# A change to a kernel

A Trainium2 kernel in Tile. Each change is traced through the code before it is run; then its result is given, and at the end why.

## The inputs

The reference program's inputs, by name, type and shape:

~~~text
L0_attn_x: float32 [8, 1024, 256]
L0_attn_Wq: float32 [16, 256, 64]
L0_attn_Wk: float32 [16, 256, 64]
L0_attn_Wv: float32 [16, 256, 64]
L0_attn_Wp: float32 [1024, 256]
L0_attn_bp: float32 [256]
L0_attn_rel_table: float32 [33, 16]
L0_ffn_W_r: float32 [256, 256]
L0_ffn_W_k: float32 [256, 256]
L0_ffn_W_v: float32 [256, 256]
L0_ffn_mu_r: float32 [256]
L0_ffn_mu_k: float32 [256]
~~~

## The kernel

This version passes the check below. Lines that stand in the diff are not repeated here, as marked.

~~~python
from contextlib import ExitStack
import concourse.bass as bass
import concourse.tile as tile
from concourse import mybir
from concourse.masks import make_identity
from concourse._compat import with_exitstack
F32 = mybir.dt.float32
AF = mybir.ActivationFunctionType
ALU = mybir.AluOpType
AX = mybir.AxisListType
PSUM = bass.MemoryType.PSUM
# ... lines 12 to 17 stand in the diff
    tc: tile.TileContext,
    x: bass.AP,
    Wq: bass.AP,
    Wk: bass.AP,
    Wv: bass.AP,
    Wp: bass.AP,
    bp: bass.AP,
    rel_table: bass.AP,
    W_r: bass.AP,
    W_k: bass.AP,
    W_v: bass.AP,
    mu_r: bass.AP,
    mu_k: bass.AP,
    out: bass.AP,
):
    nc = tc.nc
    B, T, C = x.shape
    H, _, D = Wq.shape
    P = 128
# ... lines 37 to 54 stand in the diff
    wvT = const.tile([P, NC, C], F32, name="wvT")
    bp_bc = const.tile([P, C], F32, name="bp_bc")
# ... lines 57 to 102 stand in the diff
        nc.vector.tensor_tensor(
            line[:, :, P : P + MAX_REL],
            tab[:, 1 : MAX_REL + 1, :].rearrange("p k h -> p h k"),
            tab[:, 0:1, :].rearrange("p k h -> p h k").to_broadcast([P, H, MAX_REL]),
# ... lines 107 to 402 stand in the diff
    "L0_attn_Wk",
    "L0_attn_Wv",
    "L0_attn_Wp",
    "L0_attn_bp",
    "L0_attn_rel_table",
    "L0_ffn_W_r",
    "L0_ffn_W_k",
    "L0_ffn_W_v",
    "L0_ffn_mu_r",
    "L0_ffn_mu_k",
]
_OUTS = [((8, 1024, 256), "float32")]
def kernel(**inputs):
    import numpy as _np
    import concourse.bacc as _bacc
    import concourse.tile as _tile
    from concourse import mybir as _mybir
    from concourse.bass_utils import run_bass_kernel_spmd as _run
    nc = _bacc.Bacc("TRN2", target_bir_lowering=False, num_devices=1)
    arrays, args = {}, []
    for name in _INS:
        a = _np.ascontiguousarray(inputs[name])
        arrays[f"in_{name}_dram"] = a
        args.append(nc.dram_tensor(f"in_{name}_dram", a.shape, _mybir.dt.from_np(a.dtype), kind="ExternalInput").ap())
    for i, (shape, dtype) in enumerate(_OUTS):
        dt = _mybir.dt.from_np(_np.dtype(dtype))
        args.append(nc.dram_tensor(f"out_{i}_dram", shape, dt, kind="ExternalOutput").ap())
    with _tile.TileContext(nc) as tc:
        tile_attn_ffn_block(tc, *args)
    r = _run(nc, [arrays], core_ids=[0])
    got = tuple(r.results[0][f"out_{i}_dram"] for i in range(len(_OUTS)))
    return got[0]
~~~

## The check

Each version is built for the chip and then run in the instruction-level simulator with its race detector on. The run must end, and the outputs must be finite and agree with the reference within bounds. A version can fail by a data race, a semaphore race, a deadlock, NaN or inf, wrong values, a read of memory that it has not written, or a refusal by the build. The simulator fills memory that was never written with NaN and refuses most reads of bytes that still belong to an earlier tile. Tile gives a tile its slot at its first write; tiles of one tag take their slots in the order in which the code first writes them, while other ready work may be reordered; a deadlock over slots is found when the kernel is built.

## Change 1, to the kernel above

~~~diff
--- before.py
+++ after.py
@@ -12,6 +12,7 @@
 EPS = 1e-5
 MAX_REL = 16
 MASKED = -1e30
+ORDER = (7, 1, 6, 0, 5, 3, 4, 2)
 @with_exitstack
 def tile_attn_ffn_block(
     ctx: ExitStack,
@@ -37,18 +38,19 @@
     NT = T // P
     NC = C // P
     NPAIR = H // 2
-    QB = 512
-    NQB = T // QB
-    TPB = QB // P
+    NCP = NT // 2
+    CT = 2 * P
+    HB = 512
     BW = P + MAX_REL
     WL = P - 1 + BW
+    QD = 32
+    NQ = P // QD
     QSCALE = D**-0.5
+    assert (NT, NC) == (8, 2)
     const = ctx.enter_context(tc.tile_pool(name="const", bufs=1))
+    ctx.enter_context(tc.manual_schedule())
     ident = const.tile([P, P], F32, name="ident")
     make_identity(nc, ident)
-    wq_sb = const.tile([P, NC, H * D], F32, name="wq_sb")
-    wk_sb = const.tile([P, NC, H * D], F32, name="wk_sb")
-    wv_sb = const.tile([P, NC, H * D], F32, name="wv_sb")
     wp_sb = const.tile([P, NPAIR, C], F32, name="wp_sb")
     wrT = const.tile([P, NC, C], F32, name="wrT")
     wkT = const.tile([P, NC, C], F32, name="wkT")
@@ -57,46 +59,80 @@
     mu = const.tile([P, 2, NC], F32, name="mu")
     onem = const.tile([P, 2, NC], F32, name="onem")
     bm = const.tile([P, H, BW], F32, name="bm")
-    mhalf = const.tile([P, NT], F32, name="mhalf")
+    mhalf = const.tile([P, 2], F32, name="mhalf")
     nc.gpsimd.memset(mhalf, -0.5)
-    big = ctx.enter_context(tc.tile_pool(name="big", bufs=1))
     dram = ctx.enter_context(tc.tile_pool(name="dram", bufs=1, space=bass.MemoryType.DRAM))
-    ps_s = ctx.enter_context(tc.tile_pool(name="ps_s", bufs=2, space=PSUM))
-    ps_t = ctx.enter_context(tc.tile_pool(name="ps_t", bufs=2, space=PSUM))
+    ps_l = ctx.enter_context(tc.tile_pool(name="ps_l", bufs=1, space=PSUM))
+    ps_h = ctx.enter_context(tc.tile_pool(name="ps_h", bufs=1, space=PSUM))
     ps_m = ctx.enter_context(tc.tile_pool(name="ps_m", bufs=2, space=PSUM))
-    n_evac = [0]
-    def evac(dst, src):
-        n_evac[0] += 1
-        if n_evac[0] % 2:
-            nc.vector.tensor_copy(dst, src)
-        else:
-            nc.scalar.copy(dst, src)
-    def load_x(b):
-        xb = big.tile([P, NT, C], F32, tag="xb", name=f"xb_{b}", bufs=2)
-        for g in range(NQB):
-            nc.sync.dma_start(
-                xb[:, g * TPB : (g + 1) * TPB, :],
-                x[b, g * QB : (g + 1) * QB, :].rearrange("(n p) c -> p n c", p=P),
+    small = ctx.enter_context(tc.tile_pool(name="small", bufs=4))
+    ins = ctx.enter_context(tc.tile_pool(name="ins", bufs=2))
+    acts = ctx.enter_context(tc.tile_pool(name="acts", bufs=2))
+    def pm_tile(name):
+        return ps_m.tile([P, HB], F32, tag="pm", name=name)
+    def load_rows(b, c, what):
+        t = ins.tile(
+            [P, 2, C], F32, tag=what, name=f"{what}_{b}_{c}", bufs=2 if what == "xin" else 1
+        )
+        nc.sync.dma_start(
+            t, x[b, c * CT : (c + 1) * CT, :].rearrange("(n p) c -> p n c", p=P)
+        )
+        return t
+    def load_weights(pr):
+        res = []
+        for name, w in (("wq", Wq), ("wk", Wk), ("wv", Wv)):
+            t = ins.tile([P, NC, P], F32, tag=name, name=f"{name}_{pr}")
+            for cc in range(NC):
+                nc.sync.dma_start(
+                    t[:, cc, :].rearrange("p (h d) -> p h d", d=D),
+                    w[2 * pr : 2 * pr + 2, cc * P : (cc + 1) * P, :].rearrange("h p d -> p h d"),
+                )
+            res.append(t)
+        return res
+    def norm_stats(src, what):
+        st = small.tile([P, 2, 6], F32, tag="st", name=f"st_{what}")
+        mv = small.tile([P, 2, 2], F32, tag="mv", name=f"mv_{what}")
+        for i in range(2):
+            nc.vector.bn_stats(st[:, i, :], src[:, i, :])
+            nc.vector.bn_aggr(mv[:, i, :], st[:, i, :])
+        ve = small.tile([P, 2], F32, tag="ve", name=f"ve_{what}")
+        nc.vector.tensor_scalar(ve, mv[:, :, 1], EPS, None, ALU.add)
+        rs = small.tile([P, 2], F32, tag="rs", name=f"rs_{what}")
+        nc.gpsimd.tensor_tensor(rs, ve, mhalf, ALU.pow)
+        nb = small.tile([P, 2], F32, tag="nb", name=f"nb_{what}")
+        nc.vector.scalar_tensor_tensor(nb, mv[:, :, 0], -1.0, rs, ALU.mult, ALU.mult)
+        return rs, nb
+    def normed(dst, src, rn):
+        rs, nb = rn
+        for i in range(2):
+            nc.gpsimd.tensor_scalar(
+                dst[:, i, :], src[:, i, :], rs[:, i : i + 1], nb[:, i : i + 1], ALU.mult, ALU.add
             )
-        return xb
-    xb_first = load_x(0)
-    for dst, src in ((wq_sb, Wq), (wk_sb, Wk), (wv_sb, Wv)):
-        for cc in range(NC):
-            nc.sync.dma_start(
-                dst[:, cc, :].rearrange("p (h d) -> p h d", d=D),
-                src[:, cc * P : (cc + 1) * P, :].rearrange("h p d -> p h d"),
-            )
-    nc.sync.dma_start(wp_sb, Wp.rearrange("(k p) c -> p k c", p=P))
-    nc.scalar.dma_start(bp_bc, bp.partition_broadcast(P))
-    for i, m in enumerate((mu_r, mu_k)):
-        nc.scalar.dma_start(mu[:, i, :], m.rearrange("(k p) -> p k", p=P))
-    nc.vector.tensor_scalar(onem, mu, -1.0, 1.0, ALU.mult, ALU.add)
+    def turned(dst, src, what):
+        pm = pm_tile(f"pm_t_{what}")
+        pmv = pm.rearrange("p (c t) -> p c t", c=NC)
+        for k in range(2):
+            for cc in range(NC):
+                nc.tensor.transpose(
+                    pmv[:, cc, k * P : (k + 1) * P], src[:, k, cc * P : (cc + 1) * P], ident
+                )
+        nc.scalar.copy(dst, pmv)
+    first_rows = [load_rows(0, c, "xin") for c in range(2)]
+    first_w = load_weights(0)
     with tc.tile_pool(name="prep", bufs=1) as prep:
         tab = prep.tile([P, MAX_REL + 1, H], F32, name="tab")
         nc.scalar.dma_start(
             tab.rearrange("p k h -> p (k h)"),
             rel_table[0 : MAX_REL + 1, :].rearrange("k h -> (k h)").partition_broadcast(P),
         )
+        raws = []
+        for src in (W_r, W_k, W_v):
+            raw = prep.tile([P, NC, C], F32, tag="raw", name="raw", bufs=3)
+            nc.scalar.dma_start(raw, src.rearrange("(k p) c -> p k c", p=P))
+            raws.append(raw)
+        nc.scalar.dma_start(bp_bc, bp.partition_broadcast(P))
+        for i, m in enumerate((mu_r, mu_k)):
+            nc.scalar.dma_start(mu[:, i, :], m.rearrange("(k p) -> p k", p=P))
         line = prep.tile([P, H, WL], F32, name="line")
         nc.gpsimd.memset(line[:, :, 0:P], 0.0)
         nc.gpsimd.memset(line[:, :, P + MAX_REL : WL], MASKED)
@@ -107,296 +143,394 @@
             ALU.subtract,
         )
         skew = dram.tile([P, H * WL], F32, name="skew")
-        nc.scalar.dma_start(skew, line.rearrange("p h w -> p (h w)"))
+        nc.sync.dma_start(skew, line.rearrange("p h w -> p (h w)"))
         moved = bass.AP(
             tensor=skew.tensor,
             offset=skew.offset + P - 1,
             ap=[[H * WL - 1, P], [WL, H], [1, BW]],
         )
-        nc.scalar.dma_start(bm, moved)
-        for src, dst in ((W_r, wrT), (W_k, wkT), (W_v, wvT)):
-            raw = prep.tile([P, NC, C], F32, tag="raw", name="raw", bufs=2)
-            nc.scalar.dma_start(raw, src.rearrange("(k p) c -> p k c", p=P))
+        nc.sync.dma_start(bm, moved)
+        nc.vector.tensor_scalar(onem, mu, -1.0, 1.0, ALU.mult, ALU.add)
+        for raw, dst, scale in zip(raws, (wrT, wkT, wvT), (1.0, 1.0, 0.5)):
+            pm = pm_tile("pm_w")
+            pmv = pm.rearrange("p (c t) -> p c t", c=NC)
             for cc in range(NC):
-                pt = ps_t.tile([P, QB], F32, tag="pt", name="pt_w")
                 for dd in range(NC):
                     nc.tensor.transpose(
-                        pt[:, dd * P : (dd + 1) * P], raw[:, dd, cc * P : (cc + 1) * P], ident
+                        pmv[:, cc, dd * P : (dd + 1) * P], raw[:, dd, cc * P : (cc + 1) * P], ident
                     )
-                evac(dst[:, cc, :], pt[:, :C])
-    acts = ctx.enter_context(tc.tile_pool(name="acts", bufs=2))
-    small = ctx.enter_context(tc.tile_pool(name="small", bufs=4))
-    def norm_stats(src, n, what):
-        st = small.tile([P, n, 6], F32, tag=f"st{n}", name=f"st_{what}")
-        mv = small.tile([P, n, 2], F32, tag=f"mv{n}", name=f"mv_{what}")
-        for i in range(n):
-            nc.vector.bn_stats(st[:, i, :], src[:, i, :])
-            nc.vector.bn_aggr(mv[:, i, :], st[:, i, :])
-        ve = small.tile([P, n], F32, tag=f"ve{n}", name=f"ve_{what}")
-        nc.vector.tensor_scalar(ve, mv[:, :, 1], EPS, None, ALU.add)
-        rs = small.tile([P, n], F32, tag=f"rs{n}", name=f"rs_{what}")
-        nc.gpsimd.tensor_tensor(rs, ve, mhalf[:, :n], ALU.pow)
-        return mv, rs
-    def normed(dst, src, mv, rs, i):
-        nc.vector.tensor_scalar(
-            dst, src, mv[:, i, 0:1], rs[:, i : i + 1], ALU.subtract, ALU.mult
-        )
-    def transposed(src, dst, off, i0, mv, rs, what):
-        for i in range(i0, i0 + TPB, 2):
-            pt = ps_t.tile([P, QB], F32, tag="pt", name=f"pt_{what}_{i}")
-            ptv = pt.rearrange("p (c t) -> p c t", c=NC)
-            for k in range(2):
-                xn = acts.tile([P, C], F32, tag="xn", name=f"xn_{what}_{i + k}")
-                normed(xn, src[:, i + k, :], mv, rs, i + k - i0)
+            nc.scalar.mul(dst, pmv, scale)
+    nc.sync.dma_start(wp_sb, Wp.rearrange("(k p) c -> p k c", p=P))
+    turnp = ctx.enter_context(tc.tile_pool(name="turnp", bufs=1))
+    turn_l = turnp.tile([P, NT, NQ, 2, 2, QD], F32, name="turn_l")
+    nc.vector.memset(turn_l[:, NT - 1, :, 0, :, :], 0.0)
+    turn_h = turnp.tile([P, NT // 2, NQ, 2, 2, QD], F32, name="turn_h")
+    nc.vector.memset(turn_h[:, 1, :, 0, :, :], 0.0)
+    nc.vector.memset(turn_h[:, 3, :, 0, :, :], 0.0)
+    def stages_in(b, halves):
+        for c in range(NCP):
+            box = {}
+            def s0(c=c, box=box):
+                box["x"] = first_rows[c] if b == 0 and c < 2 else load_rows(b, c, "xin")
+            def s1(c=c, box=box):
+                box["rn"] = norm_stats(box["x"], f"in_{b}_{c}")
+            def s2(c=c, box=box):
+                xn = acts.tile([P, 2, C], F32, tag="xn", name=f"xn_in_{b}_{c}")
+                normed(xn, box["x"], box["rn"])
+                box["xn"] = xn
+            def s3(c=c, box=box):
+                if c % 2 == 0:
+                    halves.append(
+                        acts.tile([P, NC, HB], F32, tag=f"xnT{c // 2}", name=f"xnT_{b}_{c // 2}")
+                    )
+                o = (c % 2) * CT
+                turned(halves[c // 2][:, :, o : o + CT], box["xn"], f"in_{b}_{c}")
+            yield from (s0, s1, s2, s3)
+    def stages_out(b, c, oT, ys):
+        box = {}
+        def s0():
+            box["x"] = load_rows(b, c, "xre")
+            box["ao"] = acts.tile([P, 2, C], F32, tag="ao", name=f"ao_{b}_{c}")
+        def mm(k):
+            def go():
+                pm = pm_tile(f"pm_p_{b}_{c}_{k}")
+                for pr in range(NPAIR):
+                    nc.tensor.matmul(
+                        pm[:, :C],
+                        oT[pr, c][:, k * P : (k + 1) * P],
+                        wp_sb[:, pr, :],
+                        start=(pr == 0),
+                        stop=(pr == NPAIR - 1),
+                    )
+                nc.vector.tensor_tensor(box["ao"][:, k, :], pm[:, :C], bp_bc, ALU.add)
+            return go
+        def s3():
+            box["rn"] = norm_stats(box["ao"], f"ao_{b}_{c}")
+        def s4():
+            y = acts.tile([P, 2, C], F32, tag=f"y{c}", name=f"y_{b}_{c}", bufs=1)
+            normed(y, box["ao"], box["rn"])
+            nc.gpsimd.tensor_tensor(y, y, box["x"], ALU.add)
+            ys[c] = y
+        return [s0, mm(0), mm(1), s3, s4]
+    def stages_ffn(b, c, ys, carry):
+        box = {}
+        def s0():
+            box["rn"] = norm_stats(ys[c], f"y_{b}_{c}")
+        def s1():
+            box["yn"] = acts.tile([P, 2, C], F32, tag="xn", name=f"yn_{b}_{c}")
+            normed(box["yn"], ys[c], box["rn"])
+        def s2():
+            ynT = acts.tile([P, NC, CT + 1], F32, tag="ynT", name=f"ynT_{b}_{c}", bufs=1)
+            if c == 0:
+                nc.gpsimd.memset(ynT[:, :, 0], 0.0)
+            else:
+                nc.gpsimd.tensor_copy(ynT[:, :, 0], carry[0])
+            turned(ynT[:, :, 1 : CT + 1], box["yn"], f"y_{b}_{c}")
+            if c + 1 < NCP:
+                carry[:] = [small.tile([P, NC], F32, tag="carry", name=f"carry_{b}_{c}")]
+                nc.gpsimd.tensor_copy(carry[0], ynT[:, :, CT])
+            box["ynT"] = ynT
+        def mix(w, name):
+            def go():
+                ynT = box["ynT"]
+                t = acts.tile([P, NC, CT], F32, tag=name, name=f"{name}_{b}_{c}", bufs=1)
                 for cc in range(NC):
-                    nc.tensor.transpose(
-                        ptv[:, cc, k * P : (k + 1) * P], xn[:, cc * P : (cc + 1) * P], ident
-                    )
-            evac(dst[:, :, off + i * P : off + (i + 2) * P], ptv)
-    def norm_in(b, xb):
-        xnT = big.tile([P, NC, T], F32, tag="xnT", name=f"xnT_{b}")
-        for g in range(NQB):
-            mv, rs = norm_stats(xb[:, g * TPB : (g + 1) * TPB, :], TPB, f"in_{b}_{g}")
-            transposed(xb, xnT, 0, g * TPB, mv, rs, f"in_{b}")
-        return xnT
-    def project_qk(b, pr, xnT):
-        res = []
-        for name, w, scale in (("q", wq_sb, QSCALE), ("k", wk_sb, 1.0)):
-            t = acts.tile([P, T], F32, tag=f"{name}T", name=f"{name}T_{b}_{pr}")
-            for g in range(NQB):
-                pm = ps_m.tile([P, QB], F32, tag="pm", name=f"pm_{name}_{b}_{pr}_{g}")
-                for cc in range(NC):
-                    nc.tensor.matmul(
-                        pm,
-                        w[:, cc, pr * P : (pr + 1) * P],
-                        xnT[:, cc, g * QB : (g + 1) * QB],
-                        start=(cc == 0),
-                        stop=(cc == NC - 1),
-                    )
-                if name == "q":
-                    nc.scalar.mul(t[:, g * QB : (g + 1) * QB], pm, scale)
-                else:
-                    nc.vector.tensor_copy(t[:, g * QB : (g + 1) * QB], pm)
-            res.append(t)
-        return res
-    def project_v(b, vg, xnT):
-        v = acts.tile([P, NT, 2 * P], F32, tag="v", name=f"v_{b}_{vg}")
-        for i in range(0, NT, 2):
-            pm = ps_m.tile([P, QB], F32, tag="pm", name=f"pm_v_{b}_{vg}_{i}")
-            pmv = pm.rearrange("p (k f) -> p k f", k=2)
-            for k in range(2):
-                for cc in range(NC):
-                    nc.tensor.matmul(
-                        pmv[:, k, :],
-                        xnT[:, cc, (i + k) * P : (i + k + 1) * P],
-                        wv_sb[:, cc, vg * 2 * P : (vg + 1) * 2 * P],
-                        start=(cc == 0),
-                        stop=(cc == NC - 1),
-                    )
-            evac(v[:, i : i + 2, :], pmv)
-        return v
-    def scores(b, pr, tb, qT, kT):
-        n = (tb + 1) * P
-        ps = [
-            ps_s.tile([P, T], F32, tag="ps", name=f"ps_{b}_{pr}_{tb}_{hh}") for hh in range(2)
-        ]
-        for c0 in range(0, n, QB):
-            c1 = min(n, c0 + QB)
-            for hh in range(2):
-                rows = slice(hh * D, (hh + 1) * D)
-                nc.tensor.matmul(
-                    ps[hh][:, c0:c1],
-                    qT[rows, tb * P : (tb + 1) * P],
-                    kT[rows, c0:c1],
-                    start=True,
-                    stop=True,
-                )
-        return ps
-    def softmax(b, pr, tb, hh, s):
-        n, h = (tb + 1) * P, 2 * pr + hh
-        w = min(n, BW)
-        nc.vector.tensor_tensor(s[:, n - w : n], s[:, n - w : n], bm[:, h, BW - w :], ALU.add)
-        nmax = small.tile([P, 1], F32, tag="nmax", name=f"nmax_{b}_{pr}_{tb}_{hh}")
-        nc.vector.tensor_reduce(nmax, s[:, :n], AX.X, ALU.max, negate=True)
-        p = acts.tile([P, T], F32, tag="p", name=f"p_{b}_{pr}_{tb}_{hh}", bufs=3)
-        tot = small.tile([P, 1], F32, tag="tot", name=f"tot_{b}_{pr}_{tb}_{hh}")
-        nc.scalar.activation(p[:, :n], s[:, :n], AF.Exp, bias=nmax, scale=1.0, accum_out=tot)
-        rcp = small.tile([P, 1], F32, tag="rcp", name=f"rcp_{b}_{pr}_{tb}_{hh}")
-        nc.vector.reciprocal(rcp, tot)
-        nc.gpsimd.tensor_scalar(p[:, :n], p[:, :n], rcp, 1.0, ALU.mult, ALU.mult)
-        return p
-    def turn(b, pr, tb, hh, p, pT):
-        col = (tb % TPB) * P
-        for q in range(tb // TPB + 1):
-            m = min(TPB, tb + 1 - q * TPB)
-            pt = ps_t.tile([P, QB], F32, tag="pt", name=f"pt_{b}_{pr}_{tb}_{hh}_{q}")
-            for j in range(m):
-                s0 = (q * TPB + j) * P
-                nc.tensor.transpose(pt[:, j * P : (j + 1) * P], p[:, s0 : s0 + P], ident)
-            evac(
-                pT[q][:, 0:m, col : col + P],
-                pt[:, : m * P].rearrange("p (j t) -> p j t", t=P),
-            )
-    def attend(b, pr, g, pTs, v, oT):
-        pm = ps_m.tile([P, QB], F32, tag="pm", name=f"pm_o_{b}_{pr}_{g}")
-        last = (g + 1) * TPB - 1
-        for j in range(last + 1):
-            c0 = max(0, j - g * TPB) * P
-            for hh in range(2):
-                rows = slice(hh * D, (hh + 1) * D)
-                f0 = (pr % 2) * P + hh * D
-                nc.tensor.matmul(
-                    pm[rows, c0:QB],
-                    v[:, j, f0 : f0 + D],
-                    pTs[hh][j // TPB][:, j % TPB, c0:QB],
-                    start=(j == 0),
-                    stop=(j == last),
-                )
-        evac(oT[:, g * QB : (g + 1) * QB], pm)
-    def attention(b, xnT):
-        oTs = [
-            big.tile([P, T], F32, tag="oT", name=f"oT_{b}_{pr}", bufs=NPAIR)
-            for pr in range(NPAIR)
-        ]
-        state = {0: (project_v(b, 0, xnT), *project_qk(b, 0, xnT))}
-        pTs = {}
-        def turn_head(pr, tb, hh, p):
-            g = tb // TPB
-            if tb % TPB == 0:
-                pTs[pr, g, hh] = [
-                    acts.tile(
-                        [P, TPB, QB], F32, tag="pT", name=f"pT_{b}_{pr}_{g}_{hh}_{q}", bufs=4
-                    )
-                    for q in range(g + 1)
-                ]
-            turn(b, pr, tb, hh, p, pTs[pr, g, hh])
-        def attend_block(pr, tb):
-            if tb % TPB == TPB - 1:
-                g = tb // TPB
-                both = [pTs.pop((pr, g, hh)) for hh in range(2)]
-                attend(b, pr, g, both, state[pr][0], oTs[pr])
-        before = None
-        for pr in range(NPAIR):
-            for tb in range(NT):
-                if tb == NT // 2 and pr + 1 < NPAIR:
-                    v = state[pr][0] if pr % 2 == 0 else project_v(b, (pr + 1) // 2, xnT)
-                    state[pr + 1] = (v, *project_qk(b, pr + 1, xnT))
-                ss = scores(b, pr, tb, *state[pr][1:])
-                ps = []
-                for hh in range(2):
-                    ps.append(softmax(b, pr, tb, hh, ss[hh]))
-                    if before is not None:
-                        turn_head(*before[:2], hh, before[2][hh])
-                if before is not None:
-                    attend_block(*before[:2])
-                before = (pr, tb, ps)
-        for hh in range(2):
-            turn_head(*before[:2], hh, before[2][hh])
-        attend_block(*before[:2])
-        return oTs
-    def project_out(b, oTs, xb):
-        for g in range(NQB):
-            i0 = g * TPB
-            ao = big.tile([P, TPB, C], F32, tag="ao", name=f"ao_{b}_{g}")
-            for k in range(0, TPB, 2):
-                pm = ps_m.tile([P, QB], F32, tag="pm", name=f"pm_p_{b}_{g}_{k}")
-                pmv = pm.rearrange("p (k c) -> p k c", k=2)
-                for kk in range(2):
-                    t0 = (i0 + k + kk) * P
-                    for pr in range(NPAIR):
-                        nc.tensor.matmul(
-                            pmv[:, kk, :],
-                            oTs[pr][:, t0 : t0 + P],
-                            wp_sb[:, pr, :],
-                            start=(pr == 0),
-                            stop=(pr == NPAIR - 1),
-                        )
-                for kk in range(2):
-                    nc.vector.tensor_tensor(ao[:, k + kk, :], pmv[:, kk, :], bp_bc, ALU.add)
-            mv, rs = norm_stats(ao, TPB, f"ao_{b}_{g}")
-            for k in range(TPB):
-                normed(ao[:, k, :], ao[:, k, :], mv, rs, k)
-            nc.gpsimd.tensor_tensor(
-                xb[:, i0 : i0 + TPB, :], xb[:, i0 : i0 + TPB, :], ao, ALU.add
-            )
-    def ffn(b, y):
-        carry = small.tile([P, NC], F32, tag="carry", name=f"carry_{b}")
-        nc.gpsimd.memset(carry, 0.0)
-        for g in range(NQB):
-            i0, t0 = g * TPB, g * QB
-            mv, rs = norm_stats(y[:, i0 : i0 + TPB, :], TPB, f"y_{b}_{g}")
-            ynT = big.tile([P, NC, QB + 1], F32, tag="ynT", name=f"ynT_{b}_{g}")
-            nc.vector.tensor_copy(ynT[:, :, 0], carry)
-            transposed(y, ynT, 1 - t0, i0, mv, rs, f"y_{b}")
-            if g + 1 < NQB:
-                carry = small.tile([P, NC], F32, tag="carry", name=f"carry_{b}_{g}")
-                nc.vector.tensor_copy(carry, ynT[:, :, QB])
-            mixed = []
-            for w, name in enumerate(("xr", "xk")):
-                t = big.tile([P, NC, QB], F32, tag=name, name=f"{name}_{b}_{g}")
-                for cc in range(NC):
-                    nc.scalar.mul(t[:, cc, :], ynT[:, cc, 0:QB], onem[:, w, cc : cc + 1])
+                    nc.scalar.mul(t[:, cc, :], ynT[:, cc, 0:CT], onem[:, w, cc : cc + 1])
                     nc.vector.scalar_tensor_tensor(
                         t[:, cc, :],
-                        ynT[:, cc, 1 : QB + 1],
+                        ynT[:, cc, 1 : CT + 1],
                         mu[:, w, cc : cc + 1],
                         t[:, cc, :],
                         ALU.mult,
                         ALU.add,
                     )
-                mixed.append(t)
-            xr, xk = mixed
-            ka = big.tile([P, NC, QB], F32, tag="ka", name=f"ka_{b}_{g}")
+                box[name] = t
+            return go
+        def keys():
+            pm = pm_tile(f"pm_k_{b}_{c}")
+            pmv = pm.rearrange("p (k f) -> p k f", k=2)
             for dd in range(NC):
-                pm = ps_m.tile([P, QB], F32, tag="pm", name=f"pm_k_{b}_{g}_{dd}")
                 for cc in range(NC):
                     nc.tensor.matmul(
-                        pm,
+                        pmv[:, dd, :],
                         wkT[:, cc, dd * P : (dd + 1) * P],
-                        xk[:, cc, :],
+                        box["xk"][:, cc, :],
                         start=(cc == 0),
                         stop=(cc == NC - 1),
                     )
-                nc.scalar.activation(ka[:, dd, :], pm, AF.Relu)
-                nc.gpsimd.tensor_tensor(ka[:, dd, :], ka[:, dd, :], ka[:, dd, :], ALU.mult)
-            f = big.tile([P, TPB, C], F32, tag="ao", name=f"f_{b}_{g}")
-            for k in range(0, TPB, 2):
-                pms = []
-                for lhs, w in ((xr, wrT), (ka, wvT)):
-                    pm = ps_m.tile([P, QB], F32, tag="pm", name=f"pm_f_{b}_{g}_{k}")
-                    for kk in range(2):
-                        for cc in range(NC):
-                            nc.tensor.matmul(
-                                pm[:, kk * C : (kk + 1) * C],
-                                lhs[:, cc, (k + kk) * P : (k + kk + 1) * P],
-                                w[:, cc, :],
-                                start=(cc == 0),
-                                stop=(cc == NC - 1),
-                            )
-                    pms.append(pm)
-                r = acts.tile([P, QB], F32, tag="r", name=f"r_{b}_{g}_{k}", bufs=1)
-                nc.scalar.activation(r, pms[0], AF.Tanh, scale=0.5)
-                nc.gpsimd.tensor_scalar(r, r, 0.5, 0.5, ALU.mult, ALU.add)
-                nc.vector.tensor_tensor(
-                    f[:, k : k + 2, :].rearrange("p k c -> p (k c)"), pms[1], r, ALU.mult
+            ka = acts.tile([P, NC, CT], F32, tag="ka", name=f"ka_{b}_{c}", bufs=1)
+            nc.scalar.activation(ka, pmv, AF.Relu)
+            nc.gpsimd.tensor_tensor(ka, ka, ka, ALU.mult)
+            box["ka"] = ka
+        def second(lhs, w, what):
+            pm = pm_tile(f"pm_{what}_{b}_{c}")
+            pmv = pm.rearrange("p (k f) -> p k f", k=2)
+            for kk in range(2):
+                for cc in range(NC):
+                    nc.tensor.matmul(
+                        pmv[:, kk, :],
+                        lhs[:, cc, kk * P : (kk + 1) * P],
+                        w[:, cc, :],
+                        start=(cc == 0),
+                        stop=(cc == NC - 1),
+                    )
+            return pmv
+        def gate():
+            r = acts.tile([P, 2, C], F32, tag="r", name=f"r_{b}_{c}", bufs=1)
+            nc.scalar.activation(r, second(box["xr"], wrT, "r"), AF.Tanh, scale=0.5)
+            box["r"] = r
+        def values():
+            f = acts.tile([P, 2, C], F32, tag="ao", name=f"f_{b}_{c}")
+            nc.vector.scalar_tensor_tensor(
+                f, box["r"], 1.0, second(box["ka"], wvT, "v"), ALU.add, ALU.mult
+            )
+            box["f"] = f
+        def s8():
+            box["rn2"] = norm_stats(box["f"], f"f_{b}_{c}")
+        def s9():
+            f = box["f"]
+            normed(f, f, box["rn2"])
+            nc.gpsimd.tensor_tensor(f, f, ys[c], ALU.add)
+            nc.sync.dma_start(
+                out[b, c * CT : (c + 1) * CT, :].rearrange("(n p) c -> p n c", p=P), f
+            )
+        return [s0, s1, s2, mix(1, "xk"), mix(0, "xr"), keys, gate, values, s8, s9]
+    def project(b, pr, name, w, g, half, dst, scale):
+        pm = pm_tile(f"pm_{name}_{b}_{pr}_{g}")
+        for cc in range(NC):
+            nc.tensor.matmul(
+                pm, w[:, cc, :], half[:, cc, :], start=(cc == 0), stop=(cc == NC - 1)
+            )
+        nc.scalar.mul(dst[:, g * HB : (g + 1) * HB], pm, scale)
+    def project_v(b, pr, w, g, half, v):
+        pm = pm_tile(f"pm_v_{b}_{pr}_{g}")
+        pmv = pm.rearrange("p (k f) -> p k f", f=P)
+        for k in range(NT // 2):
+            for cc in range(NC):
+                nc.tensor.matmul(
+                    pmv[:, k, :],
+                    half[:, cc, k * P : (k + 1) * P],
+                    w[:, cc, :],
+                    start=(cc == 0),
+                    stop=(cc == NC - 1),
                 )
-            mv, rs = norm_stats(f, TPB, f"f_{b}_{g}")
-            for k in range(TPB):
-                normed(f[:, k, :], f[:, k, :], mv, rs, k)
-            nc.gpsimd.tensor_tensor(f, f, y[:, i0 : i0 + TPB, :], ALU.add)
-            nc.sync.dma_start(
-                out[b, t0 : t0 + QB, :].rearrange("(n p) c -> p n c", p=P), f
+        nc.scalar.copy(v[:, g * NT // 2 : (g + 1) * NT // 2, :], pmv)
+    def scores(st, tb):
+        n = (tb + 1) * P
+        pool, size, tag = (ps_l, T, "sl") if n > HB else (ps_h, HB, "sh")
+        s = pool.tile([P, 2, size], F32, tag=tag, name=f"s_{st['what']}_{tb}")
+        for c0 in range(0, n, HB):
+            c1 = min(n, c0 + HB)
+            for hh in range(2):
+                rows = slice(hh * D, (hh + 1) * D)
+                nc.tensor.matmul(
+                    s[:, hh, c0:c1],
+                    st["q"][rows, tb * P : (tb + 1) * P],
+                    st["k"][rows, c0:c1],
+                    start=True,
+                    stop=True,
+                )
+        return s
+    def attend(st, k, o):
+        pm = pm_tile(f"pm_o_{st['what']}_{k}")
+        d = st["d"][k]
+        for jt in range(2 * k + 2):
+            for hh in range(2):
+                rows = slice(hh * D, (hh + 1) * D)
+                if jt <= 2 * k:
+                    dst = pm[rows, :CT].rearrange("p (g j) -> p g j", j=QD)
+                    src = d[:, jt, :, :, hh, :].rearrange("p q t j -> p (q t) j")
+                else:
+                    dst = pm[rows, :CT].rearrange("p (q t j) -> p q t j", t=2, j=QD)[:, :, 1, :]
+                    src = d[:, jt, :, 1, hh, :]
+                nc.tensor.matmul(
+                    dst,
+                    st["v"][:, jt, rows],
+                    src,
+                    start=(jt == 0),
+                    stop=(jt == 2 * k + 1),
+                )
+        nc.scalar.copy(
+            o.rearrange("p (t q j) -> p t q j", t=2, j=QD),
+            pm[:, :CT].rearrange("p (q t j) -> p t q j", t=2, j=QD),
+        )
+    units = [(b, pr) for b in range(B) for pr in range(NPAIR)]
+    NU = len(units)
+    xnT = {b: [] for b in range(B)}
+    oT = {b: {} for b in range(B)}
+    ys = {b: {} for b in range(B)}
+    state = {}
+    weights = {0: first_w}
+    def unit(u):
+        if u not in state:
+            b, pr = units[u]
+            state[u] = {
+                "what": f"{b}_{pr}",
+                "q": acts.tile([P, T], F32, tag="q", name=f"q_{b}_{pr}"),
+                "k": acts.tile([P, T], F32, tag="k", name=f"k_{b}_{pr}"),
+                "v": acts.tile([P, NT, P], F32, tag="v", name=f"v_{b}_{pr}"),
+                "d": {},
+            }
+        return state[u]
+    def do_qk(u, name, g):
+        if u < NU:
+            b, pr = units[u]
+            i, scale = {"q": (0, QSCALE), "k": (1, 1.0)}[name]
+            project(b, pr, name, weights[u][i], g, xnT[b][g], unit(u)[name], scale)
+    def do_v(u, g):
+        b, pr = units[u]
+        project_v(b, pr, weights[u][2], g, xnT[b][g], unit(u)["v"])
+    def do_av(u, k):
+        if u >= 0:
+            b, pr = units[u]
+            o = acts.tile([P, CT], F32, tag=f"oT{k}", name=f"oT_{b}_{pr}_{k}", bufs=NPAIR + 1)
+            attend(state[u], k, o)
+            oT[b][pr, k] = o
+    def soft_a(u, tb, s):
+        n = (tb + 1) * P
+        w = min(n, BW)
+        pr = units[u][1]
+        nc.vector.tensor_tensor(
+            s[:, :, n - w : n], s[:, :, n - w : n], bm[:, 2 * pr : 2 * pr + 2, BW - w :], ALU.add
+        )
+        nmax = small.tile([P, 2], F32, tag="nmax", name=f"nmax_{u}_{tb}")
+        nc.vector.tensor_reduce(nmax, s[:, :, :n], AX.X, ALU.max, negate=True)
+        tot = small.tile([P, 2], F32, tag="tot", name=f"tot_{u}_{tb}")
+        return {"u": u, "tb": tb, "s": s, "nmax": nmax, "tot": tot, "p": []}
+    def soft_exp(z, hh):
+        n = (z["tb"] + 1) * P
+        size, tag = (T, "pl") if n > HB else (HB, "ph")
+        p = acts.tile([P, size], F32, tag=tag, name=f"p_{z['u']}_{z['tb']}_{hh}", bufs=3)
+        nc.scalar.activation(
+            p[:, :n],
+            z["s"][:, hh, :n],
+            AF.Exp,
+            bias=z["nmax"][:, hh : hh + 1],
+            scale=1.0,
+            accum_out=z["tot"][:, hh : hh + 1],
+        )
+        z["p"].append(p)
+    def soft_scale(z):
+        n = (z["tb"] + 1) * P
+        rcp = small.tile([P, 2], F32, tag="rcp", name=f"rcp_{z['u']}_{z['tb']}")
+        nc.vector.reciprocal(rcp, z["tot"])
+        for hh in range(2):
+            p = z["p"][hh]
+            nc.gpsimd.tensor_scalar(
+                p[:, :n], p[:, :n], rcp[:, hh : hh + 1], 1.0, ALU.mult, ALU.mult
             )
-    xb = xb_first
-    xnT = norm_in(0, xb)
-    for b in range(B):
-        nxt = load_x(b + 1) if b + 1 < B else None
-        oTs = attention(b, xnT)
-        if nxt is not None:
-            xnT = norm_in(b + 1, nxt)
-        project_out(b, oTs, xb)
-        ffn(b, xb)
-        xb = nxt
+    def turn(z, hh):
+        tb = z["tb"]
+        n = (tb + 1) * P
+        buf = turn_l if n > HB else turn_h
+        nc.vector.transpose(
+            buf[:, : tb + 1, :, tb % 2, hh, :].rearrange("p a r j -> p (a r) j"),
+            z["p"][hh][:, :n].rearrange("p (a j) -> p a j", j=QD),
+        )
+    def shuffle(u, k):
+        nj = 2 * k + 2
+        big = nj > NT // 2
+        buf = turn_l if big else turn_h
+        d = turnp.tile(
+            [P, NT if big else NT // 2, NQ, 2, 2, QD],
+            F32,
+            tag="dl" if big else "dh",
+            name=f"d_{u}_{k}",
+        )
+        for r in range(NQ):
+            for q in range(NQ):
+                nc.sync.dma_start(
+                    d[r * QD : (r + 1) * QD, :nj, q, :, :, :].rearrange("p a t h j -> p a (t h j)"),
+                    buf[q * QD : (q + 1) * QD, :nj, r, :, :, :].rearrange("p a t h j -> p a (t h j)"),
+                )
+        state[u]["d"][k] = d
+    steps = [(u, tb) for u in range(NU) for tb in ORDER]
+    def run_all(stages):
+        for s in stages:
+            s()
+    run_all(stages_in(0, xnT[0]))
+    for name in "kq":
+        for g in range(2):
+            do_qk(0, name, g)
+    out_q, ffn_q, in_q = [], [], []
+    live = {}
+    live[0] = scores(unit(0), ORDER[0])
+    soft = {}
+    for i in range(len(steps) + 2):
+        u, it = divmod(i, NT)
+        b = min(u, NU - 1) // NPAIR
+        pr = u % NPAIR
+        if i + 1 < len(steps):
+            nu, ntb = steps[i + 1]
+            live[i + 1] = scores(unit(nu), ntb)
+        fill = []
+        if it == 0 and u < NU:
+            fill = [lambda: do_v(u, 0)]
+            if u + 1 < NU:
+                weights[u + 1] = load_weights(units[u + 1][1])
+            if pr == 0 and b + 1 < B:
+                in_q = list(stages_in(b + 1, xnT[b + 1]))
+        elif it == 1 and u < NU:
+            fill = [lambda: do_v(u, 1)]
+        elif it == 2:
+            fill = [lambda: do_av(u - 1, 2)]
+        elif it == 3:
+            fill = [lambda: do_av(u - 1, 1)]
+        elif it == 4:
+            fill = [lambda: do_qk(u + 1, "k", 0), lambda: do_qk(u + 1, "q", 1)]
+        elif it == 5:
+            fill = [lambda: do_qk(u + 1, "k", 1)]
+        elif it == 6:
+            fill = [lambda: do_av(u, 3), lambda: do_qk(u + 1, "q", 0)]
+        elif it == 7:
+            fill = [lambda: do_av(u, 0)]
+        if fill:
+            fill[0]()
+        if i < len(steps):
+            soft[i] = soft_a(*steps[i], live.pop(i))
+            soft_exp(soft[i], 0)
+        for f in fill[1:]:
+            f()
+        if i < len(steps):
+            soft_exp(soft[i], 1)
+        if 0 <= i - 1 < len(steps):
+            soft_scale(soft[i - 1])
+        if i - 2 >= 0:
+            z = soft.pop(i - 2)
+            for hh in range(2):
+                turn(z, hh)
+            if (i - 2) % NT in (2, 3, 6, 7):
+                shuffle(z["u"], z["tb"] // 2)
+        done = None
+        if it in (6, 7) and pr == NPAIR - 1 and u < NU:
+            done = (b, 3 if it == 6 else 0)
+        elif it in (2, 3) and pr == 0 and u > 0 and u < NU:
+            done = (b - 1, 2 if it == 2 else 1)
+        if out_q:
+            out_q.pop(0)()
+        elif ffn_q and it not in (6, 7):
+            ffn_q.pop(0)()
+        if done:
+            out_q += stages_out(*done, oT[done[0]], ys[done[0]])
+            if done[1] == 1:
+                carry = []
+                for c in range(NCP):
+                    ffn_q += stages_ffn(done[0], c, ys[done[0]], carry)
+        if in_q and it % 2 == 1:
+            in_q.pop(0)()
+        if u < NU and it == 3 and pr == NPAIR - 1:
+            run_all(in_q)
+            in_q = []
+    run_all(out_q)
+    run_all(ffn_q)
+    b = B - 1
+    for k in (2, 1):
+        do_av(NU - 1, k)
+    for k in (2, 1):
+        run_all(stages_out(b, k, oT[b], ys[b]))
+    carry = []
+    for c in range(NCP):
+        run_all(stages_ffn(b, c, ys[b], carry))
 _INS = [
     "L0_attn_x",
     "L0_attn_Wq",
~~~

### Trace

1. Hunks in order.
 - Constants: `ORDER`, `QD`, `NQ`, `CT`, `HB`, an assert and `tc.manual_schedule()`. Resident q/k/v weights go.
 - Pools: `ps_l` and `ps_h` with one buffer, `ps_m` with two. `ins` streams rows and weights. `small` and `acts` are opened early.
 - Prep: three `raw` buffers, `skew` and `bm` DMAs moved to sync, `wvT` scaled by 0.5.
 - `turn_l` and `turn_h` are fixed tiles with memsets. `dl` and `dh` have one buffer.
 - Stages: `stages_in`, `stages_out`, `stages_ffn`, using tags `xre` (1), `ao` (2), `y{c}` (1), `ynT` (1), `oT{k}` (NPAIR+1).
 - Attention: paired-head scores, `soft_a`, `soft_exp` (`pl` and `ph`, 3), vector transpose, DMA `shuffle`, `attend`.
 - Main loop: 8·NPAIR steps per batch, each popping at most one stage from `out_q` or `ffn_q`.

2. PSUM banks. `[P, 2, 1024]` fp32 is 8 KiB, four banks. `[P, 2, 512]` is two banks, and `ps_m` takes two. The total is 8 of 8. Each matmul piece is at most 512 columns inside one bank, since `c0` steps by `HB`.

3. Do two live score tiles meet in one tag? `ORDER` alternates n > 512 (7, 6, 5, 4) with n ≤ 512 (1, 0, 3, 2), and the wrap from 2 to 7 alternates too. `live[i + 1]` reuses the slot of step i-1, whose last `soft_exp` was written one trip earlier. No conflict there.

4. Transpose layout. The vector transpose handles 32×32 blocks, as the Trainium skill states of VectorE, so `buf[q*32+s, jt, r, t, hh, ti]` holds p at query q*32+ti and key jt*128+r*32+s. `shuffle` moves partition block q, index r to partition block r, index q, which puts the key on the partition. For jt = 2k+1, `attend` takes only t = 1, so stale t = 0 data is unused. The bytes copied but never written by a turn are jt 7 of `turn_l`, and jt 1 and 3 of `turn_h`. The three `memset` lines cover them.

5. Order of d. Turns at lag 2 give shuffles of k=3 at it 4, k=0 at it 5, k=2 at it 0 and k=1 at it 1 of the next unit. Their attends come at it 6, 7, 2 and 3. Each single `dl` or `dh` slot is read before its next writing. Correct.

6. Accumulation in `attend`. At jt = 0 both heads use `start` on rows 0–63 and 64–127. These are separate quadrants, and the clearing works per bank and quadrant. All 256 columns are covered. The output copy turns (q t j) into (t q j), which matches `oT[pr, c][:, k * P : ...]`.

7. SBUF, with H from the passing code. D = 64 follows from `Wp.rearrange("(k p) c -> p k c", p=P)` into NPAIR slots. The removed code bounds H. At H = 16 the old tiles (24 KiB weights, 32 KiB `oT`, 32 KiB `pT` and the rest) already total about 205 KiB. NPAIR = 10 adds about 18 KiB and would not have fitted, so NPAIR is at most 8.
 New total at NPAIR = 8: const 25128, ins 12288, turnp 49152, acts 122888, small 480 before padding, which is 209936. The usable space is about 208 KiB, so it fits narrowly.

8. `pl` slots. Trip i writes `soft_exp(soft[i], 0)` and `soft_exp(soft[i], 1)` before `turn(z, hh)` of step i-2, which has the same tag. Four tiles are wanted with `bufs=3`. The fourth waits for `turn(i-2, 0)`, written later in the trip. That turn needs only the scaling of step i-2, written in trip i-1, and the vector work before it (`reciprocal` of step i-1) does not need the blocked exp. Engines that run ahead of each other get through. Work taken strictly in code order across all engines would stop here, at i = 2. What `manual_schedule` does is not printed, so this stays a possibility.

9. Do stages keep up with steps? A batch puts 4 × 5 = 20 stages in `out_q` and 4 × 10 = 40 in `ffn_q`, 60 in all. `out_q` has precedence, and `elif ffn_q and it not in (6, 7)` skips two trips of eight.
 Take NPAIR = 8, L the last unit of batch 0 and N the next. Block 3 is queued at L it 6, so pops start at L it 7: k=3 runs at L7, N0–N3; k=0 at N4–N7, N+1 it 0; k=2 at N+1 it 1–5; k=1 at N+1 it 6, 7 and N+2 it 0–2.
 Ffn pops then run at N+2 it 3–5 (3) and at it 0–5 of N+3 to N+7 (30). That makes 33 of 40, and at N+7 it 6 and 7 the next batch's outputs take over. Seven stages of `stages_ffn(0, 3, ...)` remain, `s9` among them.

10. Consequence. With M the unit after N+7, batch 1's block 3 reaches `s4` at M it 3. It first writes `y = acts.tile([P, 2, C], F32, tag=f"y{c}", ..., bufs=1)` for c = 3. That slot still belongs to batch 0's `y3`, whose last read is `nc.gpsimd.tensor_tensor(f, f, ys[c], ALU.add)` in `s9`. `ffn_q` resumes only at M+2 it 3, so `s9` is written at M+3 it 3. The writer (`normed` into y) and that last reader are both on GpSimd, writer first. The queue is FIFO by the Trainium skill, so in code order the writer waits for an instruction behind it, and every later `soft_scale` is stuck as well.

11. Could reordering free it? At NPAIR = 8 only y3 is blocked, so unlimited reordering might carry the leftover stages past it, although `xre` with one buffer also holds up the next `load_rows` on sync. At NPAIR = 4 only 9 of 40 stages are done before the outputs return, and none of the four y tags is free. Both `ao` slots are then held by outputs waiting on y, while `f` uses tag `ao` behind them in code order, so reordering cannot free it. NPAIR = 2 is worse. A context named `manual_schedule` suggests code order, which makes NPAIR = 8 a cycle too.

12. Remaining places. `oT{k}` has a spare slot, and at NPAIR = 8 its readers are written before the slot returns. `carry` rotates over four slots. `values` computes (tanh+1)·pm with `wvT` halved, which equals the old gate. `weights[u + 1]` is loaded at it 0 and used from it 4. With B = 8 the second batch does occur.

13. Weighing. Layout, banks and values close. The fault is the backlog of step 9 meeting the single-buffered `y{c}`: the new y waits for a read written after it on the same engine. The `pl` shortage of step 8 points to the same class. The forecast is a slot deadlock, found at build. The doubt is how freely the scheduler moves work under `manual_schedule`.

Verdict before the run: it deadlocks (chance of passing: 24 in 100).

### Result

The version deadlocked.

~~~text
DeadlockException: Deadlock detected!
Tile y_1_3_5980 (needed by I-5981, InstTensorScalarPtr from kernel.py::108) is waiting for a slot of tag 'y3' of pool 'acts' (bufs=1); all of that tag's slots are held by y_0_3_2992.
Tile s_2_0_4_6044 (needed by I-6045, InstMatmult from kernel.py::326) is waiting for a slot of tag 'sl' of pool 'ps_l' (bufs=1); all of that tag's slots are held by s_2_0_5_5950.
If the tiles on a line above must be live at the same time, raise bufs= for their tag or give some of them another tag.
  line 564, in kernel: with _tile.TileContext(nc) as tc:
~~~

## Trying a fix

Steps 9 and 10 found it: y_1_3 wants tag y3 (bufs=1) of y_0_3 while batch 0's s9 is still queued. The sl wait of s_2_0_4 follows from that. Sixty stages meet 53 usable trips per batch, so extra buffers only postpone it; the skip must go.

~~~diff
--- before.py
+++ after.py
@@ -509,5 +509,5 @@
         if out_q:
             out_q.pop(0)()
-        elif ffn_q and it not in (6, 7):
+        elif ffn_q:
             ffn_q.pop(0)()
         if done:
~~~

The message numbers fit NPAIR = 8. Ffn pops then start at N+2 it 3: 5, then 32 in N+3 to N+6, and the last 3 at N+7 it 0 to 2, before the next outputs begin at it 7. Every batch repeats this, so no backlog grows. No space is added. The risks are a later fault in race or values that the build stop hid, and stages sharing PSUM tag pm with the attends at it 6 and 7. Chance of passing: 82 in 100.

The patched version passed the check.

The pass confirms that the build and the check accept the patched version, which was not run on a chip. The patch cures the fault for the check; it gives up keeping it 6 and 7 free of FFN stages, with four trips to spare. "Every batch repeats this" is false: the last batch's FFN runs after the loop. "The skip must go" is too strong: by the count of stages, two pops in some of the other trips would also clear the backlog, though that was not run. "The `sl` wait [...] follows" is only likely. NPAIR = 8 follows from the printed shape of `L0_attn_Wq` and `NPAIR = H // 2`.

## Why change 1 failed

A single-slot tile needs its last read placed before the next first write of its tag when both sit on one engine that issues in the written order, as under `tc.manual_schedule()` here. `tc.manual_schedule()` keeps that order on GpSimd; the build enforces the slot. Before the change, `project_out` wrote y in place into `xb`, and `ffn(b, xb)` followed directly, so all reads of one batch's y were written before the next batch's outputs. No queue could fall behind.

On a chip. The build stops while the instructions are being ordered, so no program exists and nothing reaches a chip.

The trace in hindsight. Steps 9 and 10 decided it, and the message matches them. Step 4 has one false clause, without effect on the verdict: jt 1 of `turn_h` at t = 0 is written by a turn, that of tb 2, but only after the first `shuffle` of k = 0 has copied it, so its `memset` is still needed. The recount agrees on 33 of 40, seven stages left, 209936 bytes and eight banks.

NPAIR = 8 follows from printed lines, the shape of `L0_attn_Wq` and `NPAIR = H // 2`, and does not need step 7's bound. The patched version has 8·NPAIR trips for 60 stages. Seven pairs give 56, and the stages left would again include the `s9` of c = 3, so its pass supports eight. The guess about `manual_schedule` in steps 8 and 11 is settled in part: no reordering freed y3. The `pl` shortage of step 8 stands unchanged in the patched version and did not stop the build, so step 13's support from it falls away.

To carry over. Where a hand-written loop pops queued stages and one queue has precedence, count the pops available per round against the stages queued, and check for each tag that the read which frees a slot does not stand, on an engine that issues in the written order, behind the write that needs the slot or behind work that waits for that write. A freeing read that is written later but does not wait in this way, as in step 8, need not deadlock.
